# A change to a kernel

A Trainium2 kernel in raw Bass. Each change is traced through the code before it is run; then its result is given, and at the end why.

## The inputs

The reference program's inputs, by name, type and shape:

~~~text
L0_attn_x: float32 [4, 1024, 256]
L0_attn_W0: float32 [256, 256]
L0_attn_A_init: float32 [256, 8]
L0_attn_B_init: float32 [8, 256]
L0_attn_log_lr: float32 [256]
L0_attn_Wq: float32 [256, 256]
L0_attn_Wk: float32 [256, 256]
L0_attn_Wv: float32 [256, 256]
L0_attn_Wo: float32 [256, 256]
L0_attn_Wg: float32 [256, 256]
L0_attn_ln_g: float32 [256]
L0_attn_ln_b: float32 [256]
L0_attn_ls_g: float32 [256]
L0_ffn_gate_w: float32 [16, 256]
L0_ffn_Wg: float32 [16, 512, 256]
L0_ffn_Wu: float32 [16, 512, 256]
L0_ffn_Wd: float32 [16, 256, 512]
L0_ffn_Ws_g: float32 [512, 256]
L0_ffn_Ws_u: float32 [512, 256]
L0_ffn_Ws_d: float32 [256, 512]
L1_attn_gamma: float32 [256]
L1_attn_beta: float32 [256]
L1_attn_Wq: float32 [256, 1024]
L1_attn_Wkv: float32 [256, 2048]
L1_attn_Wo: float32 [1024, 256]
L1_ffn_Wr: float32 [8, 256]
L1_ffn_br: float32 [8]
L1_ffn_Wl1: float32 [8, 256, 1024]
L1_ffn_bl1: float32 [8, 1024]
L1_ffn_Wl2: float32 [8, 512, 256]
L1_ffn_bl2: float32 [8, 256]
L1_ffn_biases_N: float32 [8]
~~~

## The kernel

This version passes the check below. Parts that the changes do not touch are left out, as marked.

~~~python
from contextlib import ExitStack
import numpy as np
import concourse.bass as bass
from concourse import mybir
F32 = mybir.dt.float32
F32R = mybir.dt.float32r
I32 = mybir.dt.int32
U32 = mybir.dt.uint32
ALU = mybir.AluOpType
ACT = mybir.ActivationFunctionType
AX = mybir.AxisListType.X
ds = bass.ds
P = 128
B, T, C = 4, 1024, 256
N = B * T
NT = N // P
KC = C // P
CH = 512
NCH = N // CH
TC = CH // P
# ... lines 21 to 25 left out
HEADS, DH = 16, 64
INNER = HEADS * DH
PAIRS = HEADS // 2
TB = T // P
QKV = 3 * 2 * DH
SCALE = DH ** -0.5
# ... lines 32 to 35 left out
class Steps:
    def __init__(self, eng, sem, per_turn=None):
        self.eng, self.sem, self.per_turn = eng, sem, per_turn
# ... lines 39 to 41 left out
    def end(self, turns):
        assert self.k == self.per_turn, (self.k, self.per_turn)
        self.base, self.turn, self.k = self.base + turns * self.per_turn, None, 0
# ... lines 45 to 47 left out
    def wait(self):
        at = self.base + self.k
        self.eng.wait_ge(self.sem, at if self.turn is None else self.turn * self.per_turn + at)
class Scope:
# ... lines 52 to 54 left out
    def sb(self, name, cols, dt=F32, rows=P):
        return self.ctx.enter_context(self.nc.sbuf_tensor(f"{self.name}_{name}", [rows, cols], dt))
    def banks(self):
        ps = self.ctx.enter_context(self.nc.psum_tensor(f"{self.name}_ps", [P, 8 * CH], F32))
        self.all_banks = ps[:, :]
        return [ps[:, i * CH:(i + 1) * CH] for i in range(8)]
    def sem(self, name):
        self.held.append(self.nc.alloc_semaphore(f"{self.name}_{name}"))
        return self.held[-1]
# ... lines 64 to 71 left out
def tiles(ap, n=TC):
    return ap.rearrange("p (t c) -> p t c", t=n)
class Norm:
# ... lines 75 to 94 left out
    def invert(self, dve, st):
        dve.wait_ge(self.std_ready, 1)
        st.done(dve.reciprocal(self.rstd[:, :], self.std[:, :]))
        st.wait()
        st.done(dve.tensor_tensor(out=self.t[:, :], in0=self.var[:, :], in1=self.rstd[:, :], op=ALU.mult))
        st.wait()
        st.done(dve.tensor_tensor(out=self.t[:, :], in0=self.t[:, :], in1=self.rstd[:, :], op=ALU.mult))
        st.wait()
        st.done(dve.tensor_scalar(self.t[:, :], self.t[:, :], -0.5, 1.5, ALU.mult, ALU.add))
        st.wait()
        st.done(dve.tensor_tensor(out=self.rstd[:, :], in0=self.rstd[:, :], in1=self.t[:, :], op=ALU.mult))
        st.wait()
def normalize(nc, name, d, first):
    with ExitStack() as ctx:
# ... lines 109 to 112 left out
        ident = s.sb("ident", P)
        gate_w = s.sb("gate_w", KC * n_exp)
        gain, off = s.sb("gain", KC), s.sb("off", KC)
        nx, nh = Norm(s, "nx"), Norm(s, "nh")
# ... lines 117 to 123 left out
        ps = s.banks()
# ... lines 125 to 137 left out
        with nc.Block() as block:
            @block.sync
            def _(sp):
# ... lines 141 to 174 left out
            def _(dve):
# ... lines 176 to 203 left out
                with dve.Fori(0, H) as i:
                    st.loop(i, 2 * 2 * TC)
                    for u in range(2):
                        dve.wait_ge(turned_ps[u], KC * i)
                        dve.wait_ge(stored[u], 16 * i)
                        for t in range(TC):
                            at = i * (2 * TC) + (u * TC + t)
# ... lines 211 to 215 left out
                        for t in range(TC):
                            at = i * (2 * TC) + (u * TC + t)
# ... lines 218 to 228 left out
                with dve.Fori(0, H) as i:
                    st.loop(i, 2 * TC)
                    for u in range(2):
                        dve.wait_ge(turned_ps[u], KC * H + KC * i)
                        dve.wait_ge(stored[u], 16 * H)
                        for t in range(TC):
                            at = i * (2 * TC) + (u * TC + t)
# ... lines 236 to 241 left out
            def _(pe):
# ... lines 243 to 265 left out
            def _(act):
# ... lines 267 to 285 left out
                with act.Fori(0, H) as i:
                    for u in range(2):
                        if not first:
                            act.wait_ge(stored[u], 16 * H + 16 * KC * i)
                        for c in range(KC):
                            act.wait_ge(turned_ps[u], KC * H + KC * i + c + 1)
                            dst = d.hT[:, ds(i * (2 * CH) + c * N + u * CH, CH)] if first else turned[u][:, c * CH:(c + 1) * CH]
# ... lines 293 to 295 left out
def first_layer(nc, d):
    with ExitStack() as ctx:
# ... lines 298 to 306 left out
        ident = s.sb("ident", P)
# ... lines 308 to 320 left out
        ps = s.banks()
# ... lines 322 to 326 left out
        k_ps, v_ps, y_ps, q_ps, g_ps, o_ps, ffn_ps, dn_ps = (s.sem(x) for x in ("k_ps", "v_ps", "y_ps", "q_ps", "g_ps", "o_ps", "ffn_ps", "dn_ps"))
        k_done, y_done, th_done, gel_done, dn_done = (s.sem(x) for x in ("k_done", "y_done", "th_done", "gel_done", "dn_done"))
        v_read, q_read, o_done, hid_done, s_done = (s.sem(x) for x in ("v_read", "q_read", "o_done", "hid_done", "s_done"))
# ... lines 330 to 334 left out
        with nc.Block() as block:
            @block.sync
            def _(sp):
# ... lines 338 to 356 left out
            def _(pe):
                pe.wait_ge(router_in, 32)
                for t in range(NT):
                    b, j = t // TB, t % TB
                    at = (j * B + b) * E0
# ... lines 362 to 434 left out
            def _(act):
# ... lines 436 to 442 left out
                with act.Fori(0, HB) as i:
                    for u in range(2):
# ... lines 445 to 453 left out
                        for c in range(KC):
                            act.wait_ge(y_ps, 2 * g + c + 1)
                            act.activation(y_sb[c][:, :], ps[c], ACT.Copy).then_inc(y_done, 1)
# ... lines 457 to 462 left out
                        for j in range(2):
                            act.wait_ge(dn_ps, 2 * g + j + 1)
                            act.activation(z_st[u][:, j * 2 * C:(j + 1) * 2 * C], ps[4 + j], ACT.Copy).then_inc(dn_done, 1)
# ... lines 466 to 468 left out
            def _(dve):
# ... lines 470 to 494 left out
                with dve.Fori(0, HB) as i:
                    st.loop(i, 2 * (2 * 3 + 4 * KC) + KC)
                    for u in range(2):
# ... lines 498 to 501 left out
                        def pick(r):
                            st.done(dve.max(best[:, :], work[:, :]))
                            st.wait()
                            at = i * 32 + (u * 2 + r) * 8
# ... lines 506 to 544 left out
                        for c in range(KC):
                            dve.wait_ge(th_done, 2 * g + c + 1)
                            dve.scalar_tensor_tensor(out=o_sb[c][:, :], in0=th[c][:, :], scalar=1.0, in1=t_sb[c][:, :],
                                                     op0=ALU.add, op1=ALU.mult).then_inc(o_done, 1)
                        dve.wait_ge(xr_in[u], 16 * (i + 1))
                        for j in range(2):
                            dve.wait_ge(o_ps, 2 * g + j + 1)
                            half = xr[u][:, j * 2 * C:(j + 1) * 2 * C]
                            dve.tensor_tensor(out=half, in0=half, in1=ps[2 + j], op=ALU.add).then_inc(s_done, 1)
# ... lines 554 to 563 left out
def experts(nc, d):
    with ExitStack() as ctx:
        s = Scope(nc, "ex", ctx)
        wg, wu, wd = ([s.sb(f"{n}{u}", w) for u in range(2)] for n, w in (("wg", KC * F0), ("wu", KC * F0), ("wd", KF * C)))
        ident = s.sb("ident", P)
# ... lines 569 to 574 left out
        ps = s.banks()
        consts, picked, go = s.sem("consts"), s.sem("picked"), s.sem("go")
        w_in, gathered, scattered = s.sems("w_in"), s.sems("gathered"), s.sems("scattered")
        t_ps, xt_done, ffn_ps, gel_done, hid_done, dn_ps, eo_done = (s.sem(x) for x in ("t_ps", "xt_done", "ffn_ps", "gel_done", "hid_done", "dn_ps", "eo_done"))
        HE = E0 // 2
        with nc.Block() as block:
            @block.sync
            def _(sp):
                sp.dma_start(ident[:, :], d.ident).then_inc(consts, 16)
                def load(e, u):
                    sp.dma_start(wg[u][:, :], d.w["eg"][ds(e * P, P), :]).then_inc(w_in[u], 16)
                    sp.dma_start(wu[u][:, :], d.w["eu"][ds(e * P, P), :]).then_inc(w_in[u], 16)
                    sp.dma_start(wd[u][:, :], d.w["ed"][ds(e * P, P), :]).then_inc(w_in[u], 16)
# ... lines 588 to 595 left out
            def _(pool):
                by_expert = d.slot_row[:, :].rearrange("p (b e) -> p b e", b=B)
                def gather(i, u):
                    pool.wait_ge(scattered[u], 16 * B * i)
                    pool.tensor_copy(rows[u][:, :].unsqueeze(2), by_expert[:, :, ds(i * 2 + u, 1)]).then_inc(picked, 1)
# ... lines 601 to 606 left out
                def scatter(i, u):
                    pool.wait_ge(eo_done, B * (i * 2 + u + 1))
                    pool.wait_ge(scattered[1 - u], 16 * B * (i + u))
# ... lines 610 to 623 left out
                for u in range(2):
                    pool.wait_ge(scattered[u], 16 * B * HE)
            @block.tensor
            def _(pe):
                def turn(i, u):
                    e = i * 2 + u
                    pe.wait_ge(gathered[u], 16 * B * (i + 1))
# ... lines 631 to 635 left out
                def expert(i, u, follow):
                    e = i * 2 + u
                    pe.wait_ge(xt_done, KC * (e + 1))
                    pe.wait_ge(w_in[u], 48 * (i + 1))
# ... lines 640 to 646 left out
                    pe.wait_ge(eo_done, B * e)
# ... lines 648 to 656 left out
                with pe.Fori(0, HE - 1) as i:
# ... lines 658 to 662 left out
            def _(act):
                def turned(e, u):
                    for c in range(KC):
                        act.wait_ge(t_ps, KC * e + c + 1)
                        act.activation(xT[u][c][:, :], ps[c], ACT.Copy).then_inc(xt_done, 1)
# ... lines 668 to 672 left out
                with act.Fori(0, HE - 1) as i:
# ... lines 674 to 680 left out
            def _(dve):
                with dve.Fori(0, HE) as i:
                    for u in range(2):
                        e = i * 2 + u
                        for f in range(KF):
                            dve.wait_ge(gel_done, KF * e + f + 1)
                            dve.tensor_tensor(out=hid[f][:, :], in0=gel[f % 2][:, :], in1=ps[3 + 2 * (f % 2)], op=ALU.mult).then_inc(hid_done, 1)
                        dve.wait_ge(scattered[u], 16 * B * i)
                        for b in range(B):
                            if b % 2 == 0:
                                dve.wait_ge(dn_ps, 2 * e + b // 2 + 1)
# ... lines 692 to 721 stand in the diff
        out.append((kind, n, list(range(ring, ring + uses))))
        ring += uses
    return out, ring
def attention(nc, d):
    with ExitStack() as ctx:
        s = Scope(nc, "at", ctx)
# ... lines 728 to 734 stand in the diff
        t1, t2, rot = ([s.sb(f"{n}{j}", 4 * DH) for j in range(2)] for n in ("t1", "t2", "rot"))
        parts = s.sb("parts", TB * 12 * DH)
# ... lines 737 to 747 stand in the diff
            at = n % 2 * 2 * CH
            return s.all_banks[:, at:at + (n // 2 + 1) * P]
        consts, bf_done = s.sem("consts"), s.sem("bf_done")
        h_in, y_out = s.sem("h_in"), s.sem("y_out")
        w_in = s.sems("w_in")
        qkv_ps, qkv_read, rot_done, hi_done, lo_done = (s.sem(x) for x in ("qkv_ps", "qkv_read", "rot_done", "hi_done", "lo_done"))
# ... lines 754 to 773 stand in the diff
            return parts[:, t * 12 * DH:(t + 1) * 12 * DH].rearrange("p (m o c) -> p m o c", m=4, o=3)
        with nc.Block() as block:
            @block.sync
# ... lines 777 to 808 stand in the diff
                                                 w[1 - u][:, k * QKV:(k + 1) * QKV], start=k == 0, stop=k == KC - 1)
                            last.then_inc(qkv_ps, 1)
                        elif kind == "X":
                            m, half = n % 6, n // 6
                            pe.wait_ge(lo_done, nx * TB + 4 * (half + 1))
                            bank = uses[0] % 2
                            pe.wait_ge(read[bank], r + uses[0] // 2)
                            for t in range(4):
# ... lines 817 to 837 stand in the diff
                            for j, use in enumerate(uses):
                                bank = use % 2
# ... lines 840 to 895 stand in the diff
                            bank = uses[0] % 2
                            act.wait_ge(full[bank], r + uses[0] // 2 + 1)
# ... lines 898 to 910 stand in the diff
                        pool.tensor_tensor(out=rot[n % 2][:, :], in0=t1[n % 2][:, :], in1=t2[n % 2][:, :], op=ALU.add).then_inc(rot_done, 1)
                    def low(n):
                        pool.wait_ge(hi_done, nx * TB + n + 1)
                        x4 = rot[n % 2][:, :].rearrange("p (m c) -> p m c", m=4)
                        p4 = tile_parts(n)
                        pool.tensor_tensor(out=p4[:, :, 1, :], in0=x4, in1=p4[:, :, 0, :], op=ALU.subtract).then_inc(lo_done, 1)
                    if plan is not LAST[0]:
                        for n in range(TB + 1):
                            if n < TB:
                                rotate(n)
                            if n >= 1:
                                low(n - 1)
                run(pool, act_on)
# ... lines 924 to 959 stand in the diff
                                              op=ALU.mult).then_inc(qkv_read, 1)
                            if n >= 1:
                                high(n - 1)
                            if alone and n == TB - 1:
                                high(n)
# ... lines 965 to 977 stand in the diff
        W = NT * E1
        ident, before, ones = s.sb("ident", P), s.sb("before", P), s.sb("ones", P)
        logT = s.sb("logT", N, rows=E1)
        br, bias, rank = s.sb("br", E1), s.sb("bias", E1), s.sb("rank", E1)
        tile_no = s.sb("tile_no", SLOT_TILES)
        xn = s.sb("xn", NT * C)
        sc, bi, w, tmp, slot = (s.sb(n, W) for n in ("sc", "bi", "w", "tmp", "slot"))
        m = [s.sb(f"m{k}", W) for k in range(TOP)]
        both, tot, run_ = s.sb("both", W), s.sb("tot", W), s.sb("run", W)
        line = s.sb("line", W)
        top, sums = s.sb("top", NT), s.sb("sums", NT)
        wk = [s.sb(f"wk{k}", NT) for k in range(TOP)]
        cnt, cnt_i, til, end, off = s.sb("cnt", E1), s.sb("cnt_i", E1, I32), s.sb("til", E1), s.sb("end", E1), s.sb("off", E1)
        eid = [s.sb(f"eid{j}", SLOT_TILES) for j in range(2)]
        slot_f = s.sb("slot_f", TOP * NT)
        ps = s.banks()
        consts, log_in, xn_in = s.sem("consts"), s.sem("log_in"), s.sem("xn_in")
        tok_ps, less_max, expd, masks, counted, steps, slots_done, sent = (s.sem(x) for x in (
# ... lines 996 to 1000 left out
        def over_t(ap):
            return ap[:, :].unsqueeze(1).to_broadcast([P, NT, E1])
        with nc.Block() as block:
            @block.sync
            def _(sp):
                sp.dma_start(logT[:, :], d.logT["n1"]).then_inc(log_in, 16)
                for dst, src in ((ident, d.ident), (before, d.before), (br, d.w["br"]), (bias, d.w["bias"]), (rank, d.rank), (tile_no, d.tile_no)):
                    sp.dma_start(dst[:, :], src).then_inc(consts, 16)
                sp.dma_start(tiles(xn[:, :], NT), d.xn["n1"].rearrange("(t p) c -> p t c", p=P)).then_inc(xn_in, 16)
            @block.gpsimd
            def _(pool):
# ... lines 1012 to 1019 left out
            def _(pe):
# ... lines 1021 to 1027 left out
                pe.matmul(ps[2][:, 0:W], ones[:, :], both[:, :], start=True, stop=True).then_inc(counted, 1)
            @block.scalar
            def _(act):
                act.wait_ge(less_max, 1)
                act.activation(w[:, :], w[:, :], ACT.Exp).then_inc(expd, 1)
            @block.vector
            def _(dve):
# ... lines 1035 to 1093 left out
def moe(nc, d):
    with ExitStack() as ctx:
# ... lines 1096 to 1098 left out
        ident = s.sb("ident", P)
# ... lines 1100 to 1104 left out
        ps = s.banks()
        consts = s.sem("consts")
        x_in, y_out = s.sems("x_in"), s.sems("y_out")
        xt_ps, xt_done, a_ps, b_ps, a_read, silu_done, b_read, hid_done, ht_ps, ht_done, y_ps, y_done = (s.sem(x) for x in (
# ... lines 1109 to 1112 left out
        def run(eng, step):
            step(0, 0, True, False)
            with eng.Fori(0, IN_LOOP) as i:
                for u in range(2):
                    step(i * 2 + 1 + u, 1 - u, False, False)
            step(L - 1, 1, False, True)
        def expert_of(eng, j):
            return eng.value_load(d.tile_expert[0:1, ds(j, 1)], min_val=0, max_val=E1 - 1)
        with nc.Block() as block:
            @block.sync
            def _(sp):
                for dst, src in ((ident, d.ident), (w1, d.w["w1"]), (w2, d.w["w2"]), (b1, d.w["bl1"]), (b2, d.w["bl2"])):
                    sp.dma_start(dst[:, :], src).then_inc(consts, 16)
                def load(j, u):
                    sp.dma_start(xs[u][:, :], d.xd[ds(j * P, P), :]).then_inc(x_in[u], 16)
                def store(j, u):
                    sp.wait_ge(y_done, j + 1)
                    sp.dma_start(d.yd[ds(j * P, P), :], yo[u][:, :]).then_inc(y_out[u], 16)
# ... lines 1131 to 1139 left out
                for u in range(2):
                    sp.wait_ge(y_out[u], 16 * (L // 2))
            @block.tensor
            def _(pe):
# ... lines 1144 to 1150 left out
                def step(j, u, first, last_one):
                    e = expert_of(pe, j)
                    def half(o, bank, signal):
# ... lines 1154 to 1188 left out
            def _(act):
                def x_turned(j, u):
                    act.wait_ge(xt_ps, j + 1)
                    act.activation(xT[u][:, :], ps[5][:, 0:C], ACT.Copy).then_inc(xt_done, 1)
                def h_turned(j):
                    act.wait_ge(ht_ps, j + 1)
                    act.activation(hT[:, :], ps[4], ACT.Copy).then_inc(ht_done, 1)
# ... lines 1196 to 1207 left out
            def _(dve):
                dve.wait_ge(consts, 16 * 5)
                def out(j, u, n):
                    e = expert_of(dve, j)
                    dve.wait_ge(y_out[u], n)
                    dve.wait_ge(y_ps, j + 1)
                    dve.tensor_tensor(out=yo[u][:, :], in0=ps[6][:, 0:C], in1=b2[:, ds(e * C, C)], op=ALU.add).then_inc(y_done, 1)
                def step(j, u, first, last):
                    e = expert_of(dve, j)
                    dve.wait_ge(a_ps, j + 1)
                    dve.tensor_tensor(out=gate[u][:, :], in0=ps[2 * u], in1=b1[:, ds(e * (2 * H1), H1)], op=ALU.add).then_inc(a_read, 1)
                    dve.wait_ge(b_ps, j + 1)
                    dve.tensor_tensor(out=up[u][:, :], in0=ps[2 * u + 1], in1=b1[:, ds(e * (2 * H1) + H1, H1)], op=ALU.add).then_inc(b_read, 1)
# ... lines 1221 to 1228 left out
def combine(nc, d):
    with ExitStack() as ctx:
# ... lines 1231 to 1234 left out
        steps = s.sem("steps")
        with nc.Block() as block:
            @block.gpsimd
            def _(pool):
                for g in range(NCH):
# ... lines 1240 to 1242 left out
                    for t in range(TC):
                        for k in range(TOP):
                            at = k * NT + g * TC + t
                            pool.indirect_dma_start(out=y[u][k][:, t * C:(t + 1) * C], out_offset=None, in_=d.yd,
                                                    in_offset=bass.IndirectOffsetOnAxis(ap=d.tok_slot[:, at:at + 1], axis=0)).then_inc(gathered[u], 16)
            @block.sync
            def _(sp):
                with sp.Fori(0, NCH // 2) as i:
                    for u in range(2):
                        sp.wait_ge(stored[u], 16 * i)
                        sp.dma_start(tiles(x[u][:, :]), rows_of(d.x2, i * 2 + u)).then_inc(loaded[u], 16)
                        sp.dma_start(tiles(a[u][:, :]), rows_of(d.y, i * 2 + u)).then_inc(loaded[u], 16)
                    for u in range(2):
                        sp.wait_ge(out_done[u], i + 1)
                        sp.dma_start(rows_of(d.out, i * 2 + u), tiles(x[u][:, :])).then_inc(stored[u], 16)
# ... lines 1258 to 1260 left out
            def _(act):
# ... lines 1262 to 1266 left out
            def _(dve):
# ... lines 1268 to 1291 left out
def zero_slots(nc, d):
    with ExitStack() as ctx:
# ... lines 1294 to 1296 left out
        made, stored = s.sem("made"), s.sem("stored")
        with nc.Block() as block:
            @block.vector
            def _(dve):
                dve.memset(z[:, :], 0.0).then_inc(made, 1)
            @block.sync
            def _(sp):
# ... lines 1304 to 1310 left out
def build(nc, d):
    def scratch(name, shape):
        return nc.dram_tensor(name, shape, F32, kind="Internal").ap()
# ... lines 1314 to 1318 left out
    with ExitStack() as kept:
        k = Scope(nc, "kept0", kept)
        d.slot_row, d.slot_w = k.sb("slot_row", E0 * B, I32), k.sb("slot_w", E0 * B)
        with ExitStack() as wide:
            w = Scope(nc, "wide", wide)
            d.xnT, d.hT = w.sb("xnT", KC * N), w.sb("hT", KC * N)
# ... lines 1325 to 1337 left out
def kernel(**inputs):
# ... lines 1339 to 1343 left out
    def each(a):
        return np.concatenate([cols(m) for m in a], 1)
    def every(a):
        return np.broadcast_to(a.reshape(1, -1), (P, a.size))
    v = {n: np.asarray(a) for n, a in inputs.items()}
    a0, f0, a1, f1 = ({n[len(p):]: a for n, a in v.items() if n.startswith(p)} for p in ("L0_attn_", "L0_ffn_", "L1_attn_", "L1_ffn_"))
    w = {
        "A": a0["A_init"].T, "B": a0["B_init"], "W0": cols(a0["W0"]), "Wo": cols(a0["Wo"].T), "ls": every(a0["ls_g"]),
        "lr": cols(a0["log_lr"][:, None]), "Wk": cols(a0["Wk"].T), "Wv": cols(a0["Wv"].T), "Wq": cols(a0["Wq"].T), "Wg": cols(a0["Wg"].T),
        "Ws_g": cols(f0["Ws_g"].T), "Ws_u": cols(f0["Ws_u"].T), "Ws_d": cols(f0["Ws_d"].T),
        "eg": np.concatenate([cols(m.T) for m in f0["Wg"]]), "eu": np.concatenate([cols(m.T) for m in f0["Wu"]]),
        "ed": np.concatenate([cols(m.T) for m in f0["Wd"]]),
        "wo1": cols(a1["Wo"]),
        "w1": each(f1["Wl1"]), "w2": each(f1["Wl2"]), "bl1": every(f1["bl1"]), "bl2": every(f1["bl2"]),
        "br": every(f1["br"]), "bias": every(f1["biases_N"]),
    }
    three = (a1["Wq"], a1["Wkv"][:, :INNER], a1["Wkv"][:, INNER:])
# ... lines 1361 to 1374 stand in the diff
        "tile_no": every(np.arange(SLOT_TILES, dtype=np.float32)),
    }
    nc = bacc.Bacc("TRN2", target_bir_lowering=False, num_devices=1)
    arrays = {}
    def given(name, a):
        arrays["in_" + name] = a = np.ascontiguousarray(a)
        return nc.dram_tensor("in_" + name, list(a.shape), mybir.dt.from_np(a.dtype), kind="ExternalInput").ap()
    d = Arrays()
    d.x = given("x", a0["x"].reshape(N, C))
    d.w = {n: given("w_" + n, a) for n, a in w.items()}
    d.gate_w = {"n0": given("gate_w", cols(f0["gate_w"].T)), "n1": given("Wr", cols(f1["Wr"].T))}
# ... lines 1386 to 1388 left out
    d.ident, d.pos, d.row0, d.cos, d.sin, d.mask = t["ident"], t["pos"], t["row0"], t["cos"], t["sin"], t["mask"]
    d.before, d.rank, d.tile_no = t["before"], t["rank"], t["tile_no"]
    d.out = nc.dram_tensor("out", [N, C], F32, kind="ExternalOutput").ap()
    build(nc, d)
    r = run_bass_kernel_spmd(nc, [arrays], core_ids=[0])
    return r.results[0]["out"].reshape(B, T, C)
~~~

## The check

Each version is built for the chip and then run in the instruction-level simulator with its race detector on. The run must end, and the outputs must be finite and agree with the reference within bounds. A version can fail by a data race, a semaphore race, a deadlock, NaN or inf, wrong values, a read of memory that it has not written, or a refusal by the build. The simulator fills memory that was never written with NaN and refuses most reads of bytes that still belong to an earlier tile. The race detector takes semaphore waits and drains, with what follows from them, as order. Queue order serves between TensorE's matmuls and transposes, except in the row-tile case below; on another engine it does not order a compute instruction's write after an earlier compute instruction's read, whatever the distance. It also counts as data races, when nothing orders them, two engines on one PSUM bank and 32-partition quadrant, reads included; two matmuls from different row tiles of one tiling mode into one bank and quadrant; and two Pool instructions in which different Q7 cores both read or both write the same 16 partitions, the cores being counted from each operand's start partition. A wait on an engine's compute instruction covers its earlier compute instructions. Most reads of SBUF or PSUM bytes last written under another tensor's name are refused, padding included.

## Change 1, to the kernel above

~~~diff
--- before.py
+++ after.py
@@ -692,30 +692,41 @@
                             dve.tensor_scalar(eo[u][:, b * C:(b + 1) * C], ps[6 + b // 2][:, (b % 2) * C:(b % 2 + 1) * C],
                                               d.slot_w[:, ds(b * E0 + e, 1)], None, ALU.mult).then_inc(eo_done, 1)
 UNITS = 2 * TB
+LAG = 4
+QW = 2 * P
 BF16 = mybir.dt.bfloat16
 def pair_plan(now, follow):
     plan, x = [], 0
     def add(*event):
         plan.append(event)
-    for n in range(UNITS + 2 if now else TB):
-        if now and n < UNITS:
-            add("S", n)
-        if follow and n < TB:
-            add("A", n)
-        if now and n >= 2:
-            add("T", n - 2)
-        if now and n == TB + 2:
-            add("V", 0)
-        if now and follow and (5 <= n < 11 or n >= 12) and x < 12:
+    def turned_operands(count):
+        nonlocal x
+        for _ in range(count if follow else 0):
             add("X", x)
             x += 1
-    while follow and x < 12:
-        add("X", x)
-        x += 1
     if now:
-        add("V", 1)
-        for j in range(4):
-            add("W", j)
+        for n in range(LAG, UNITS + LAG):
+            if n < UNITS:
+                add("S", n)
+            elif follow:
+                add("N", n - UNITS)
+            add("T", n - LAG)
+            if follow and n - LAG < TB:
+                add("A", n - LAG)
+            if n % 4 == 0 and n > 4:
+                add("V", n // 4 - 2)
+            if n % 4 == 2 and n > 6:
+                add("W", n // 4 - 2)
+            turned_operands(2 if 9 <= n < 12 or 13 <= n < 16 else 0)
+        add("V", 3)
+        add("W", 3)
+    else:
+        for n in range(TB):
+            add("A", n)
+        turned_operands(12)
+        for n in range(LAG):
+            add("N", n)
+    assert x == (12 if follow else 0)
     out, ring = [], 0
     for kind, n in plan:
         uses = {"T": n // 2 // 4 + 1, "X": 1, "W": 1}.get(kind, 0)
@@ -728,7 +739,7 @@
         h = s.sb("h", KC * T)
         w = [s.sb(f"w{u}", KC * QKV) for u in range(2)]
         wo = s.sb("wo", PAIRS * C)
-        cos, sin = s.sb("cos", TB * 4 * DH), s.sb("sin", TB * 4 * DH)
+        cos, sin = s.sb("cos", TB * 2 * DH), s.sb("sin", TB * 4 * DH)
         ident = s.sb("ident", P)
         ident_b, mask_b = s.sb("ident_b", P, BF16), s.sb("mask_b", P, BF16)
         mask = s.sb("mask", P)
@@ -737,11 +748,11 @@
         qT = [[s.sb(f"qT{u}{e}", T, F32R) for e in range(2)] for u in range(2)]
         kT = [[[s.sb(f"kT{u}{e}{o}", T, F32R) for o in range(2)] for e in range(2)] for u in range(2)]
         v = [s.sb(f"v{u}", TB * 2 * DH) for u in range(2)]
-        p = [s.sb(f"p{j}", T) for j in range(3)]
-        pT = [[s.sb(f"pT{half}{e}", (half + 1) * 4 * CH) for e in range(2)] for half in range(2)]
+        p = [s.sb(f"p{j}", T) for j in range(LAG)]
+        pT = [[s.sb(f"pT{j}{e}", (j + 1) * 2 * QW) for e in range(2)] for j in range(4)]
         nmax, rsum = s.sb("nmax", UNITS), s.sb("rsum", UNITS)
         oT = s.sb("oT", T)
-        y = s.sb("y", TB * C)
+        y, y_stage = s.sb("y", TB * C), s.sb("y_stage", TB * C)
         ps = s.banks()
         ring = [ps[4], ps[5]]
         def scores(n):
@@ -754,20 +765,26 @@
         s_ps, max_done, exp_done, inv_done, norm_done = (s.sem(x) for x in ("s_ps", "max_done", "exp_done", "inv_done", "norm_done"))
         full, read = s.sems("full"), s.sems("read")
         o_ps, o_done = s.sem("o_ps"), s.sem("o_done")
-        y_zero = s.sem("y_zero")
+        y_staged, y_zero = s.sem("y_staged"), s.sem("y_zero")
         FIRST_PLAN, BOTH, LAST = pair_plan(False, True), pair_plan(True, True), pair_plan(True, False)
         R_FIRST, R_PAIR = FIRST_PLAN[1] // 2, BOTH[1] // 2
-        R_SEQ = R_FIRST + (PAIRS - 1) * R_PAIR + LAST[1] // 2
-        assert LAST[1] == BOTH[1] - 12 and not BOTH[1] % 2
-        def run(eng, act_on, start=lambda b: None):
-            with eng.Fori(0, B) as b:
-                start(b)
-                act_on(FIRST_PLAN[0], b, -1, 1, b * R_SEQ)
-                with eng.Fori(0, PAIRS // 2 - 1) as i:
-                    for u in range(2):
-                        act_on(BOTH[0], b, i * 2 + u, u, b * R_SEQ + R_FIRST + (i * 2 + u) * R_PAIR)
-                act_on(BOTH[0], b, PAIRS - 2, 0, b * R_SEQ + R_FIRST + (PAIRS - 2) * R_PAIR)
-                act_on(LAST[0], b, PAIRS - 1, 1, b * R_SEQ + R_FIRST + (PAIRS - 1) * R_PAIR)
+        assert LAST[1] == BOTH[1] - 12 and not BOTH[1] % 2 and not FIRST_PLAN[1] % 2
+        def run(eng, act_on, end=lambda b: None):
+            act_on(FIRST_PLAN[0], -1, -1, 1)
+            with eng.Fori(0, B - 1) as b:
+                with eng.Fori(0, PAIRS // 2) as i:
+                    for u in range(2):
+                        act_on(BOTH[0], b * PAIRS + (i * 2 + u), i * 2 + u, u)
+                end(b)
+            it = (B - 1) * PAIRS
+            with eng.Fori(0, PAIRS // 2 - 1) as i:
+                for u in range(2):
+                    act_on(BOTH[0], i * 2 + (it + u), i * 2 + u, u)
+            act_on(BOTH[0], it + PAIRS - 2, PAIRS - 2, 0)
+            act_on(LAST[0], it + PAIRS - 1, PAIRS - 1, 1)
+            end(B - 1)
+        def ring_uses(plan, it):
+            return 0 if plan is FIRST_PLAN[0] else it * R_PAIR + R_FIRST
         def part(t, m, o):
             return parts[:, ((t * 4 + m) * 3 + o) * DH:((t * 4 + m) * 3 + o + 2) * DH]
         def tile_parts(t):
@@ -777,32 +794,40 @@
             def _(sp):
                 for dst, src in ((ident, d.ident), (mask, d.mask), (wo, d.w["wo1"]), (cos, d.cos), (sin, d.sin)):
                     sp.dma_start(dst[:, :], src).then_inc(consts, 16)
-                with sp.Fori(0, B) as b:
-                    sp.wait_ge(qkv_ps, b * (PAIRS * TB))
+                def open_sequence(b):
                     for c in range(KC):
                         sp.dma_start(h[:, c * T:(c + 1) * T], d.hT1[c * P:(c + 1) * P, ds(b * T, T)]).then_inc(h_in, 16)
+                    sp.wait_ge(h_in, (b + 1) * (16 * KC))
                     for u in range(2):
                         sp.dma_start(w[u][:, :], d.w["qkv"][u * P:(u + 1) * P, :]).then_inc(w_in[u], 16)
+                def other_weights(b):
                     with sp.Fori(0, PAIRS // 2 - 1) as i:
                         for u in range(2):
-                            sp.wait_ge(qkv_ps, b * (PAIRS * TB) + (i * 2 + u + 1) * TB)
+                            sp.wait_ge(qkv_ps, (b * PAIRS + (i * 2 + u + 1)) * TB)
                             sp.dma_start(w[u][:, :], d.w["qkv"][ds(i * (2 * P) + (2 + u) * P, P), :]).then_inc(w_in[u], 16)
-                    for bank in range(2):
-                        sp.wait_ge(read[bank], (b + 1) * R_SEQ)
-                    sp.dma_start(d.y[ds(b * T, T), :].rearrange("(t p) c -> p t c", p=P), tiles(y[:, :], TB)).then_inc(y_out, 16)
+                def store(b):
+                    sp.wait_ge(y_staged, b + 1)
+                    sp.dma_start(d.y[ds(b * T, T), :].rearrange("(t p) c -> p t c", p=P), tiles(y_stage[:, :], TB)).then_inc(y_out, 16)
+                open_sequence(0)
+                with sp.Fori(0, B - 1) as b:
+                    other_weights(b)
+                    sp.wait_ge(qkv_ps, (b + 1) * (PAIRS * TB))
+                    open_sequence(b + 1)
+                    store(b)
+                other_weights(B - 1)
+                store(B - 1)
                 sp.wait_ge(y_out, 16 * B)
             @block.tensor
             def _(pe):
                 pe.wait_ge(consts, 16 * 5)
                 pe.wait_ge(bf_done, 2)
-                def start(b):
-                    pe.wait_ge(h_in, 16 * KC * (b + 1))
-                def act_on(plan, b, pr, u, r):
-                    it, nx = b * PAIRS + pr, b * PAIRS + pr + 1
+                def act_on(plan, it, pr, u):
+                    r, nx = ring_uses(plan, it), it + 1
+                    last_x = max([us[0] for k_, n_, us in plan if k_ == "X"], default=0) + 1
                     for kind, n, uses in plan:
                         if kind == "A":
                             if n == 0:
-                                pe.wait_ge(w_in[1 - u], 16 * (b * (PAIRS // 2)) + 8 * (pr + u) + 16)
+                                pe.wait_ge(w_in[1 - u], (it + u) * 8 + 16)
                             pe.wait_ge(qkv_read, nx * TB + n)
                             for k in range(KC):
                                 last = pe.matmul(ps[7][:, 0:QKV], h[:, k * T + n * P:k * T + (n + 1) * P],
@@ -817,21 +842,23 @@
                                 src = part(4 * half + t, m if m < 2 else 2 + (m - 2) // 2, int(m in (3, 5)))
                                 last = pe.transpose(ring[bank][:, t * P:(t + 1) * P], src, ident[:, :])
                             last.then_inc(full[bank], 1)
-                        elif kind == "S":
+                        elif kind in "SN":
                             e, t = n % 2, n // 2
-                            if n == 0:
+                            of, x = (it, u) if kind == "S" else (nx, 1 - u)
+                            if kind == "N" and n == 0:
                                 for bank in range(2):
-                                    pe.wait_ge(read[bank], r)
-                            pe.wait_ge(exp_done, it * UNITS + max(n - 1, 0))
+                                    pe.wait_ge(read[bank], r + (last_x + 1 - bank) // 2)
+                            if plan is not FIRST_PLAN[0]:
+                                pe.wait_ge(exp_done, of * UNITS + (n - 1))
                             width = (t + 1) * P
                             for at in range(0, width, CH):
                                 to = min(at + CH, width)
                                 bank = ps[2 * e + at // CH]
-                                pe.matmul(bank[:, 0:to - at], qT[u][e][:, t * P:(t + 1) * P], kT[u][e][0][:, at:to], start=True, stop=False)
+                                pe.matmul(bank[:, 0:to - at], qT[x][e][:, t * P:(t + 1) * P], kT[x][e][0][:, at:to], start=True, stop=False)
                                 if to == width:
                                     pe.matmul(bank[:, to - at - P:to - at], ident_b[:, :], mask_b[:, :], start=False, stop=False,
                                               skip_group_check=True)
-                                last = pe.matmul(bank[:, 0:to - at], qT[u][e][:, t * P:(t + 1) * P], kT[u][e][1][:, at:to], start=False, stop=True)
+                                last = pe.matmul(bank[:, 0:to - at], qT[x][e][:, t * P:(t + 1) * P], kT[x][e][1][:, at:to], start=False, stop=True)
                             last.then_inc(s_ps, 1)
                         elif kind == "T":
                             pe.wait_ge(norm_done, it * UNITS + n + 1)
@@ -840,56 +867,56 @@
                                 pe.wait_ge(read[bank], r + use // 2)
                                 for k in range(4 * j, min(4 * j + 4, n // 2 + 1)):
                                     last = pe.transpose(ring[bank][:, (k - 4 * j) * P:(k - 4 * j + 1) * P],
-                                                        p[n % 3][:, k * P:(k + 1) * P], ident[:, :])
+                                                        p[n % LAG][:, k * P:(k + 1) * P], ident[:, :])
                                 last.then_inc(full[bank], 1)
                         elif kind == "V":
-                            before = max(x for k_, n_, us in plan if k_ == "T" and n_ <= TB * (n + 1) - 1 for x in us) + 1
+                            before = max(x for k_, n_, us in plan if k_ == "T" and n_ <= 4 * n + 3 for x in us) + 1
                             for bank in range(2):
                                 pe.wait_ge(read[bank], r + (before + 1 - bank) // 2)
-                            pe.wait_ge(o_done, 2 * it + n)
-                            for k in range(4 * (n + 1)):
-                                skip = max(0, k * P - n * CH)
+                            pe.wait_ge(o_done, 4 * it + n)
+                            for k in range(2 * (n + 1)):
+                                skip = max(0, k * P - n * QW)
                                 for e in range(2):
-                                    last = pe.matmul(ps[6][e * DH:(e + 1) * DH, skip:CH], v[u][:, (k * 2 + e) * DH:(k * 2 + e + 1) * DH],
-                                                     pT[n][e][:, k * CH + skip:(k + 1) * CH], start=k == 0, stop=k == 4 * (n + 1) - 1)
+                                    last = pe.matmul(ps[6][e * DH:(e + 1) * DH, skip:QW], v[u][:, (k * 2 + e) * DH:(k * 2 + e + 1) * DH],
+                                                     pT[n][e][:, k * QW + skip:(k + 1) * QW], start=k == 0, stop=k == 2 * (n + 1) - 1)
                             last.then_inc(o_ps, 1)
                         elif kind == "W":
                             bank = uses[0] % 2
-                            pe.wait_ge(o_done, 2 * it + n // 2 + 1)
+                            pe.wait_ge(o_done, 4 * it + n + 1)
                             pe.wait_ge(read[bank], r + uses[0] // 2)
                             for t in range(2):
                                 last = pe.matmul(ring[bank][:, t * C:(t + 1) * C], oT[:, (2 * n + t) * P:(2 * n + t + 1) * P],
                                                  wo[:, ds(pr * C, C)] if not isinstance(pr, int) else wo[:, pr * C:(pr + 1) * C],
                                                  start=True, stop=True)
                             last.then_inc(full[bank], 1)
-                run(pe, act_on, start)
+                run(pe, act_on)
             @block.scalar
             def _(act):
                 act.wait_ge(consts, 16 * 5)
                 act.activation(ident_b[:, :], ident[:, :], ACT.Copy).then_inc(bf_done, 1)
                 act.activation(mask_b[:, :], mask[:, :], ACT.Copy).then_inc(bf_done, 1)
-                def act_on(plan, b, pr, u, r):
-                    it = b * PAIRS + pr
-                    def exp(n):
-                        act.wait_ge(max_done, it * UNITS + n + 1)
-                        act.activation(p[n % 3][:, 0:(n // 2 + 1) * P], scores(n), ACT.Exp, bias=nmax[:, n:n + 1],
+                def act_on(plan, it, pr, u):
+                    r = ring_uses(plan, it)
+                    def exp(of, n):
+                        act.wait_ge(max_done, of * UNITS + n + 1)
+                        act.activation(p[n % LAG][:, 0:(n // 2 + 1) * P], scores(n), ACT.Exp, bias=nmax[:, n:n + 1],
                                        accum_out=rsum[:, n:n + 1]).then_inc(exp_done, 1)
                     late = None
                     for kind, n, uses in plan:
-                        if kind == "S":
+                        if kind in "SN":
                             if late is not None:
-                                exp(late)
-                            late = n
+                                exp(*late)
+                            late = (it if kind == "S" else it + 1), n
                         elif kind == "T":
-                            half, q = n // 8, n // 2 % 4
+                            quarter, q = n // 4, n // 2 % 2
                             for j, use in enumerate(uses):
                                 bank = use % 2
                                 k0, k1 = 4 * j, min(4 * j + 4, n // 2 + 1)
                                 act.wait_ge(full[bank], r + use // 2 + 1)
-                                dst = pT[half][n % 2][:, k0 * CH:k1 * CH].rearrange("p (k c) -> p k c", c=CH)[:, :, q * P:(q + 1) * P]
+                                dst = pT[quarter][n % 2][:, k0 * QW:k1 * QW].rearrange("p (k c) -> p k c", c=QW)[:, :, q * P:(q + 1) * P]
                                 act.activation(dst, ring[bank][:, 0:(k1 - k0) * P].rearrange("p (k c) -> p k c", c=P), ACT.Copy).then_inc(read[bank], 1)
                             if late is not None:
-                                exp(late)
+                                exp(*late)
                                 late = None
                         elif kind == "X":
                             m, half = n % 6, n // 6
@@ -898,13 +925,15 @@
                             dst = qT[1 - u][m] if m < 2 else kT[1 - u][(m - 2) // 2][m % 2]
                             act.activation(dst[:, half * CH:(half + 1) * CH], ring[bank], ACT.Copy).then_inc(read[bank], 1)
                         elif kind == "V":
-                            act.wait_ge(o_ps, 2 * it + n + 1)
-                            act.activation(oT[:, n * CH:(n + 1) * CH], ps[6], ACT.Copy).then_inc(o_done, 1)
+                            act.wait_ge(o_ps, 4 * it + n + 1)
+                            act.activation(oT[:, n * QW:(n + 1) * QW], ps[6][:, 0:QW], ACT.Copy).then_inc(o_done, 1)
+                    if late is not None:
+                        exp(*late)
                 run(act, act_on)
             @block.gpsimd
             def _(pool):
-                def act_on(plan, b, pr, u, r):
-                    nx = b * PAIRS + pr + 1
+                def act_on(plan, it, pr, u):
+                    nx = it + 1
                     def rotate(n):
                         pool.wait_ge(lo_done, nx * TB + max(n - 1, 0))
                         pool.wait_ge(qkv_read, nx * TB + n + 1)
@@ -924,36 +953,49 @@
             @block.vector
             def _(dve):
                 dve.wait_ge(consts, 16 * 5)
-                def start(b):
-                    dve.wait_ge(y_out, 16 * b)
+                dve.memset(y[:, :], 0.0).then_inc(y_zero, 1)
+                def end(b):
+                    for x in range(2):
+                        dve.wait_ge(read[x], (b + 1) * (PAIRS * R_PAIR) + R_FIRST - (6 if isinstance(b, int) else 0))
+                    dve.wait_ge(y_out, b * 16)
+                    dve.tensor_copy(y_stage[:, :], y[:, :]).then_inc(y_staged, 1)
+                    dve.wait_ge(y_staged, b + 1)
                     dve.memset(y[:, :], 0.0).then_inc(y_zero, 1)
-                def act_on(plan, b, pr, u, r):
-                    it, nx = b * PAIRS + pr, b * PAIRS + pr + 1
+                    dve.wait_ge(y_zero, b + 2)
+                def act_on(plan, it, pr, u):
+                    r, nx = ring_uses(plan, it), it + 1
                     alone = plan is FIRST_PLAN[0]
-                    def invert(n):
-                        dve.wait_ge(exp_done, it * UNITS + n + 1)
+                    def invert(of, n):
+                        dve.wait_ge(exp_done, of * UNITS + n + 1)
                         dve.reciprocal(rsum[:, n:n + 1], rsum[:, n:n + 1]).then_inc(inv_done, 1)
-                        dve.wait_ge(inv_done, it * UNITS + n + 1)
-                        buf = p[n % 3][:, 0:(n // 2 + 1) * P]
+                        dve.wait_ge(inv_done, of * UNITS + n + 1)
+                        buf = p[n % LAG][:, 0:(n // 2 + 1) * P]
                         dve.tensor_scalar(buf, buf, rsum[:, n:n + 1], None, ALU.mult).then_inc(norm_done, 1)
                     def high(n):
                         dve.wait_ge(rot_done, nx * TB + n + 1)
                         x4 = rot[n % 2][:, :].rearrange("p (m c) -> p m c", m=4).unsqueeze(2).to_broadcast([P, 4, 2, DH])
                         dve.tensor_copy(tile_parts(n)[:, :, 0:3:2, :].bitcast(F32R), x4).then_inc(hi_done, 1)
                     for kind, n, uses in plan:
-                        if kind == "S":
-                            dve.wait_ge(s_ps, it * UNITS + n + 1)
+                        if kind in "SN":
+                            of = it if kind == "S" else nx
+                            dve.wait_ge(s_ps, of * UNITS + n + 1)
                             dve.tensor_reduce(out=nmax[:, n:n + 1], in_=scores(n), axis=AX, op=ALU.max, negate=True).then_inc(max_done, 1)
-                            if n >= 1:
-                                invert(n - 1)
-                            if n == UNITS - 1:
-                                invert(n)
-                            if n == TB and plan is not LAST[0]:
+                            if n >= 2:
+                                invert(of, n - 2)
+                            elif not alone:
+                                invert(it, UNITS - 2 + n)
+                            if n == UNITS - 1 and plan is LAST[0]:
+                                invert(of, n - 1)
+                                invert(of, n)
+                            if n == TB + LAG and plan is not LAST[0]:
                                 high(TB - 1)
                         elif kind == "A":
                             dve.wait_ge(qkv_ps, nx * TB + n + 1)
                             dve.tensor_copy(v[1 - u][:, n * 2 * DH:(n + 1) * 2 * DH], ps[7][:, 4 * DH:6 * DH])
-                            dve.tensor_tensor(out=t1[n % 2][:, :], in0=ps[7][:, 0:4 * DH], in1=cos[:, n * 4 * DH:(n + 1) * 4 * DH], op=ALU.mult)
+                            dve.tensor_tensor(out=t1[n % 2][:, :].rearrange("p (m e c) -> p m e c", m=2, e=2),
+                                              in0=ps[7][:, 0:4 * DH].rearrange("p (m e c) -> p m e c", m=2, e=2),
+                                              in1=cos[:, n * 2 * DH:(n + 1) * 2 * DH].rearrange("p (m c) -> p m c", m=2).unsqueeze(2).to_broadcast([P, 2, 2, DH]),
+                                              op=ALU.mult)
                             dve.tensor_tensor(out=t2[n % 2][:, :].rearrange("p (m h c) -> p m h c", m=4, h=2),
                                               in0=ps[7][:, 0:4 * DH].rearrange("p (m h c) -> p m h c", m=4, h=2)[:, :, ::-1, :],
                                               in1=sin[:, n * 4 * DH:(n + 1) * 4 * DH].rearrange("p (m h c) -> p m h c", m=4, h=2),
@@ -965,13 +1007,13 @@
                         elif kind == "W":
                             bank = uses[0] % 2
                             if n == 0:
-                                dve.wait_ge(y_zero, b + 1)
                                 for x in range(2):
                                     dve.wait_ge(read[x], r)
                             dve.wait_ge(full[bank], r + uses[0] // 2 + 1)
                             part_y = y[:, n * 2 * C:(n + 1) * 2 * C]
                             dve.tensor_tensor(out=part_y, in0=part_y, in1=ring[bank], op=ALU.add).then_inc(read[bank], 1)
-                run(dve, act_on, start)
+                dve.wait_ge(y_zero, 1)
+                run(dve, act_on, end)
 def route(nc, d):
     with ExitStack() as ctx:
         s = Scope(nc, "rt", ctx)
@@ -1361,14 +1403,14 @@
     w["qkv"] = np.concatenate([cols(np.concatenate([m[:, p * 2 * DH:(p + 1) * 2 * DH] for m in three], 1)) for p in range(PAIRS)])
     freq = (1.0 / 10000.0 ** (np.arange(0, DH, 2, dtype=np.float32) / DH)).astype(np.float32)
     angle = (np.arange(T, dtype=np.float32)[:, None] * freq[None]).astype(np.float64)
-    def rotary(lo, hi):
+    def rotary(lo, hi, heads):
         head = np.concatenate([lo, hi], 1)
-        return each([np.concatenate([head * SCALE, head * SCALE, head, head], 1)[t * P:(t + 1) * P] for t in range(TB)]).astype(np.float32)
+        return each([np.concatenate([head * SCALE] * heads + [head] * heads, 1)[t * P:(t + 1) * P] for t in range(TB)]).astype(np.float32)
     tables = {
         "ident": np.eye(P, dtype=np.float32),
         "pos": every((1.0 / (1.0 + 0.1 * np.log(np.arange(1, T + 1, dtype=np.float64)))).astype(np.float32)),
         "row0": (np.arange(B * E0) // E0 * T).astype(np.float32)[:, None],
-        "cos": rotary(np.cos(angle), np.cos(angle)), "sin": rotary(-np.sin(angle), np.sin(angle)),
+        "cos": rotary(np.cos(angle), np.cos(angle), 1), "sin": rotary(-np.sin(angle), np.sin(angle), 2),
         "mask": np.triu(np.full((P, P), -3e38, np.float32), 1),
         "before": np.triu(np.ones((P, P), np.float32), 1),
         "rank": every(np.arange(E1, 0, -1, dtype=np.float32)),
~~~

### Trace

1. Diff inventory.
- `pair_plan`: LAG 4, QW 256, new event "N" (the next pair's first four score units), V and W in quarters.
- Buffers: `cos` halved, `p` three to four, `pT` in four sizes, new `y_stage`, new semaphore `y_staged`.
- `run`: the FIRST plan now runs once, loop over B - 1, `end` callback, `ring_uses`.
- Sync: `open_sequence`, `other_weights`, `store`.
- TensorE: new wait thresholds, S/N branch (PSUM banks 0 to 3), T, V (bank 6), W (banks 4 and 5).
- ScalarE: `exp(of, n)`, `pT` destination, V copy, trailing exp.
- VectorE: `end`, `invert(of, n)`, broadcast `cos`.
- Host: `rotary(..., heads)`.

2. Space, in bytes per partition. `cos` goes from 8192 to 4096. `p` gains 4096. `pT` goes from 2 × (8192 + 16384) = 49152 to 2 × 2048 × (1+2+3+4) = 40960. `y_stage` adds 8192. The net is -4096 + 4096 - 8192 + 8192 = 0, so space is no worse than in the passing version.

3. Plan by hand, with both `now` and `follow`. For n = 4..15 the events are S4..S15, then N0..N3 at 16..19. T0..T15 run at 4..19 and A0..A7 at 4..11. V0, V1, V2 fall at 8, 12, 16, and W0, W1, W2 at 10, 14, 18, with V3 and W3 at the end. X is 2 × 3 + 2 × 3 = 12. Ring uses are 8 + 16 (T) + 12 + 4 = 40, so `R_PAIR` is 20. LAST has 28 = 40 - 12. FIRST has 12, so `R_FIRST` is 6. All asserts hold.

4. Do the ring counts stay aligned across plans? `it * R_PAIR + R_FIRST` gives 6 at it 0 and 626 at it 31. Before it 31 each bank has had 6 + 31 × 20 = 626 reads. `end(3)` waits 4 × 160 + 6 - 6 = 640 = 626 + 14. They agree.

5. Weights: `pe.wait_ge(w_in[1 - u], (it + u) * 8 + 16)`. At it -1, u 1 it is 16 on w[0]. At it 0, u 0 it is 16 on w[1]. At it 1, u 1 it is 32, the second load of w[0]. At it 7, u 1 it is 80, the fifth, issued by `open_sequence(1)`. Is `h` ready when that passes? Sync runs `sp.wait_ge(h_in, (b + 1) * (16 * KC))` before issuing those weight DMAs, so the weight semaphore carries it. Reloading `h` waits for `qkv_ps` 64(b+1), after every projection of sequence b.

6. Could the stores block Sync? `store(b)` follows `open_sequence(b + 1)`, so pair 7's A events have their weights before `y_staged` is needed. `end(b)` waits `y_out` 16b before refilling `y_stage`, and waits on `y_staged` before the memset and on `y_zero` b + 2 after it. No cycle and no hazard appears. One store is in flight at a time.

7. `p` reuse at LAG 4: `exp(n)` writes p[n % 4], last used by unit n - 4. On ScalarE it follows T(n-4), whose `act.wait_ge(full[bank], ...)` waits for PE's transposes of that buffer. N0 follows T12 and N3 follows T15 in the same way. Closed.

8. Normalisation order: S4 of pair 0 calls invert 2, as FIRST ended with invert 0 and 1 at N2 and N3. In BOTH, N0 and N1 call `invert(it, 14)` and 15, before T14 at n = 18. In LAST, S15 calls 13, 14 and 15. Counts on `inv_done` and `norm_done` stay consecutive.

9. V at quarter n reads k = 0..2n+1. The block k = 2n+1 skips 128 columns, and its q = 1 half comes from units 4n+2 and 4n+3. Every byte read has been written. Both heads start at k = 0 on separate partition halves of bank 6. The wait on `o_done` 4it + n protects bank 6.

10. `cos`: heads = 1 yields 128 columns per tile, q-scaled then k. The broadcast view [P, 2, 2, 64] matches the projection's order q0, q1, k0, k1. Only one PSUM operand is used.

11. X then N: is the operand ready? X is last at n = 15. `last_x` counts the ring uses through the last X, and `read[bank] >= r + (last_x + 1 - bank) // 2` covers all of bank 0's and bank 1's. In FIRST `last_x` is 12, so both waits are 6, and qT[0]/kT[0] are complete. Closed by that wait.

12. Score banks in BOTH. Unit n uses `ps[2 * e + at // CH]` with e = n % 2, so n and n - 2 share banks. PE waits `exp_done >= of * 16 + (n - 1)`, meaning units through n - 2 have been read. For N0 of pair 1 it is 15: unit 14 of pair 0 is done. For N1 it is 16: unit 15 is done. Sound there.

13. The same branch in FIRST: is bank 0 protected at N2? The wait sits under `if plan is not FIRST_PLAN[0]:`. N0 writes bank 0 columns 0..127, N1 bank 2, N2 bank 0 columns 0..255, N3 bank 2. The only wait in this branch is the `read` pair, which runs at n == 0. The formula would have given -1, 0, 1, 2, so omitting it is harmless for N0 and N1 but drops the needed 1 and 2 for N2 and N3.

14. Does anything else order N2 behind the readers of N0? FIRST ends `for n in range(LAG): add("N", n)` with no T, X or A between them, so PE meets no other semaphore. VectorE reads `scores(0)` in `tensor_reduce` after `s_ps` 1, and ScalarE reads it in `ACT.Exp` after `max_done` 1. PE goes from N1's `then_inc(s_ps, 1)` straight into N2's `start=True` matmul on bank 0. Nothing waits on `max_done` or `exp_done`. The two engines' reads and PE's write touch bank 0 on all four quadrants. The Trainium skill, on PSUM, says that two engines in one bank and quadrant at once are a collision which hardware does not arbitrate. N3 against N1 on bank 2 is the same.

15. Does S4 of pair 0 repair it? Its wait, `exp_done >= 3`, comes after N2 and N3 have been issued. It is too late.

16. Weighing. The ring, weight, staging, `p` and V paths close. The FIRST plan's N2 and N3 overwrite scores that VectorE and ScalarE still read, with no ordering at all. This holds on every schedule, and it is met early in attention. Corrupted scores could also alter values, but the unordered PSUM accesses are met first. The forecast is a data race on PSUM banks 0 and 2.

Verdict before the run: it fails with a data race (chance of passing: 4 in 100).

### Result

The version failed with a data race.

~~~text
PsumBankConflict: PSUM bank conflict (core 0): DVE READ(at_ps) and the earlier PE WRITE(at_ps) both use PSUM bank 0, partitions 0-31, and nothing orders them: the earlier instruction is PE instruction #1525 and engine DVE is only synchronized with PE instructions through #1519.
Prior Instruction I-3311 :  PE Matmult out=[dt.float32@at_ps_set:[[4096, 128], [1, 256]]] in=[dt.float32r@at_kT001_set:[[1024, 128], [1, 256]], dt.float32r@at_qT00_set+128:[[1024, 128], [1, 128]]] start_tensor_calc=False stop_tensor_calc=True tile_size=(128, 128) tile_position=(0, 0)  update:S[at_s_ps]++1
Current Instruction I-7364 : DVE TensorReduce wait:S[at_s_ps]>=1 out=[dt.float32@at_nmax_set:[[16, 128], [1, 1]]] in=[dt.float32@at_ps_set:[[4096, 128], [1, 128]]] op=AluOpType.max axis=AxisListType.X negate=True  update:S[at_max_done]++1
~~~

## Trying a fix

Steps 13 and 14 found it. PE #1525 is N2's closing matmul, 256 columns from `qT00` offset 128. DVE's N0 reduction, released by `s_ps` 1, knows PE only through #1519. N2 and N3 need the skipped `exp_done` waits for 1 and 2.

~~~diff
--- before.py
+++ after.py
@@ -849,5 +849,5 @@
                                 for bank in range(2):
                                     pe.wait_ge(read[bank], r + (last_x + 1 - bank) // 2)
-                            if plan is not FIRST_PLAN[0]:
+                            if plan is not FIRST_PLAN[0] or n >= 2:
                                 pe.wait_ge(exp_done, of * UNITS + (n - 1))
                             width = (t + 1) * P
~~~

N2 now waits for `exp_done` 1 and N3 for 2; each exponential itself follows its reduction through `max_done`, so both readers of banks 0 and 2 are covered. N0 and N1 still skip thresholds -1 and 0. ScalarE issues `exp(0, 0)` on reaching N1 and `exp(0, 1)` on reaching N2, so no cycle forms. Counts and space stay unchanged. The remaining risk is a later fault that this early stop hid. Chance of passing: 88 in 100.

The patched version passed the check.

The pass confirms that the restored `exp_done` waits are enough for the check; the patched version was not run on a chip. The patch cures the fault. It gives up only the unsafe overlap of N2 and N3 with their banks' readers in FIRST and keeps the rest of the change. One edit restores both waits, so no run tests bank 2's alone.

## Why change 1 failed

Before the change, `pe.wait_ge(exp_done, it * UNITS + max(n - 1, 0))` stood unconditionally ahead of each score unit. It protected these banks.

The deciding rule is the check's, and the Trainium skill's PSUM page agrees: two engines in one bank and quadrant at once collide, without arbitration. A chip is exposed too: N2's `start=True` matmul can also overwrite scores before they are read. The chip case is not run.

The trace in hindsight. The forecast was right. Steps 13 and 14 decided it, and they hold. Recounted: space change 0 bytes, ring uses 40, 28 and 12, final read count 640, weight thresholds 16, 16, 32, 80. The patched version differs only in the guard and passes, so it settles, for the check, the doubts on `p` reuse, the `h` reload, staging, quarter V blocks and the `cos` broadcast. It also supports step 13's claim that N0 and N1 need no score wait in FIRST. Step 14's bank 2 pair follows from the printed code, though the message names bank 0 alone. The deciding steps rested on printed lines.

To carry over. When a wait becomes conditional on the plan, evaluate its dropped threshold for every event of that plan. Where that event reuses a buffer that another engine may still be using, and the remaining waits do not already imply the dropped threshold or the order it gave, that order must be put back.
